# Decoder layer: attention, decayed context gating and top-one expert feed-forward

A Trainium2 kernel in raw Bass, and a series of changes to it. Each change is traced through the code, then its result is given.

Each tile holds two 64-token sequences on 128 partitions, and `steps` runs a six-stage software pipeline over the tiles: step `s` normalises tile `s + 1`, projects tile `s`, scores tile `s - 1`, finishes attention and the context term of tile `s - 2`, routes and runs the experts of tile `s - 3`, and adds the last residual of tile `s - 4`. The first and last steps are unrolled with Python integers, and the middle ones run in a `Fori` loop of four steps per trip with register-valued tile numbers. TensorE writes all matrix products and transposes to PSUM, ScalarE and VectorE evacuate them, GpSimd computes the reciprocal roots and the squared context, and the sync engine moves data through four-slot rings such as `X`, `C` and `O`. Every stage result has its own semaphore, which rises by one per tile, and `done(eng, name, t)` waits for the count `t + 1`. Negative integer tiles make `done` emit nothing.

## The inputs

The reference program's inputs, by name, type and shape:

~~~text
x: float32 [64, 64, 128]
ctx_1024: float32 [64, 64, 128]
L0_attn_w_qkv: float32 [128, 384]
L0_attn_b_qkv: float32 [384]
L0_attn_w_fc: float32 [128, 128]
L0_attn_b_fc: float32 [128]
L0_ffn_W1: float32 [128, 64]
L0_ffn_b1: float32 [64]
L0_ffn_W2: float32 [64, 8]
L0_ffn_b2: float32 [8]
L0_ffn_expert_W: float32 [8, 128, 128]
L0_ffn_expert_b: float32 [8, 128]
~~~

## The kernel

This version passes the check below.

~~~python
from contextlib import ExitStack
import numpy as np
import concourse.bass as bass
from concourse import mybir
ALU = mybir.AluOpType
ACT = mybir.ActivationFunctionType
F32 = mybir.dt.float32
F16 = mybir.dt.float16
BF16 = mybir.dt.bfloat16
AX_X = mybir.AxisListType.X
P = 128
T = 64
HEADS = 16
DEPTH = 8
QUADS = 4
EXPERTS = 8
HIDDEN = 64
RING = 4
EPS = 1e-5
SCALE = float(DEPTH) ** -0.5
VCOL = 2 * 2 * (DEPTH + 1)
VSTREAM = 96
PARTS = 3
def decoder_layer(nc, x, ctx_in, w_qkv, b_qkv, w_fc, b_fc, w1, b1, w2, b2, ew, eb, rope, ident, decay, first, out):
    tiles = x.shape[0] * x.shape[1] // P
    x_t = x.rearrange("(n b) t d -> n (b t) d", b=2)
    ctx_t = ctx_in.rearrange("(n b) t d -> n (b t) d", b=2)
    out_t = out.rearrange("(n b) t d -> n (b t) d", b=2)
    with ExitStack() as stack:
        def sb(name, shape, dt=F32):
            return stack.enter_context(nc.sbuf_tensor(name, shape, dt))
        def sem(name):
            return stack.enter_context(nc.semaphore(name))
        w_all = sb("w_all", [P, 3 * P])
        w_qk = sb("w_qk", [P, 2 * P])
        w_v = sb("w_v", [P, P])
        rot = sb("rot", [P, 4, P])
        b_all = sb("b_all", [1, 3 * P])
        b_rot = sb("b_rot", [1, 3 * P])
        rotb = sb("rotb", [1, 4, P])
        rope_sb = sb("rope_sb", [P, 2, P])
        bres = sb("bres", [1, 2, 4 * P])
        bias_part = sb("bias_part", [1, PARTS, 4 * P], BF16)
        bias_rows = sb("bias_rows", [PARTS, 4 * P], BF16)
        ones_rows = sb("ones_rows", [PARTS, P], BF16)
        b_fc_sb = sb("b_fc_sb", [1, P])
        wfc = sb("wfc", [P, P])
        w1_sb = sb("w1_sb", [P, HIDDEN])
        b1_sb = sb("b1_sb", [HIDDEN, 1])
        w2_sb = sb("w2_sb", [HIDDEN, EXPERTS])
        b2_sb = sb("b2_sb", [P, EXPERTS])
        first_sb = sb("first_sb", [P, EXPERTS])
        ew_sb = sb("ew_sb", [P, EXPERTS, P])
        eb_sb = sb("eb_sb", [PARTS * EXPERTS, P])
        ebr = sb("ebr", [PARTS * EXPERTS, 2, P])
        ebp = sb("ebp", [PARTS * EXPERTS, PARTS, P], BF16)
        eb_rows = sb("eb_rows", [PARTS * EXPERTS, P], BF16)
        id32 = sb("id32", [P, P])
        id16 = sb("id16", [P, P], F16)
        idb = sb("idb", [P, P], BF16)
        neg_id = sb("neg_id", [P, P], BF16)
        decay_sb = sb("decay_sb", [P, P])
        eps_sb = sb("eps_sb", [P, 1])
        half = sb("half", [P, 1])
        X = sb("X", [P, RING, P])
        C = sb("C", [P, RING, P])
        st = sb("st", [P, 3, 6])
        mv = sb("mv", [P, 3, 2, 2])
        ve = sb("ve", [P, 3, 1])
        rstd = sb("rstd", [P, 3, 2, 1])
        xn1 = sb("xn1", [P, 2, P])
        xT = sb("xT", [P, 2, P])
        parts = sb("parts", [P, 2, 2, HEADS, 4, DEPTH], F16)
        qkT = sb("qkT", [P, 2, 2, QUADS, P], F16)
        V = sb("V", [P, RING, 7 * VCOL + VSTREAM])
        mx = sb("mx", [P, 2, HEADS])
        mhi = sb("mhi", [P, 2, HEADS], BF16)
        mlo = sb("mlo", [P, 2, HEADS], BF16)
        E = sb("E", [P, 2, 2 * 512])
        ET = sb("ET", [P, 2, 8, P])
        rec = sb("rec", [P, HEADS])
        att = sb("att", [P, P])
        attT = sb("attT", [P, P])
        x1 = sb("x1", [P, 2, P])
        kv = sb("kv", [P, 2, P])
        gated = sb("gated", [P, P])
        x2 = sb("x2", [P, RING, P])
        xn3 = sb("xn3", [P, 2, P])
        x3T = sb("x3T", [P, 2, P])
        hT = sb("hT", [HIDDEN, P])
        lg = sb("lg", [P, EXPERTS])
        top = sb("top", [P, 2])
        pick = sb("pick", [P, EXPERTS])
        mask = sb("mask", [P, 2, PARTS, EXPERTS], BF16)
        maskT = sb("maskT", [PARTS * EXPERTS, P], BF16)
        xm = sb("xm", [P, EXPERTS, P])
        O = sb("O", [P, RING, P])
        ps_s = stack.enter_context(nc.psum_tensor("ps_s", [P, 2, 512], F32))
        ps_t = stack.enter_context(nc.psum_tensor("ps_t", [P, 2, 512], F32))
        ps_p = stack.enter_context(nc.psum_tensor("ps_p", [P, 512], F32))
        ps_q = stack.enter_context(nc.psum_tensor("ps_q", [P, 1024], F16))
        ps_c = stack.enter_context(nc.psum_tensor("ps_c", [P, 512], F32))
        ps_d = stack.enter_context(nc.psum_tensor("ps_d", [P, 512], F32))
        ps_v = ps_q[:, 0:2 * P].bitcast(F32)
        x_in = [sem(f"x_in{u}") for u in range(RING)]
        c_in = [sem(f"c_in{u}") for u in range(RING)]
        o_out = [sem(f"o_out{u}") for u in range(RING)]
        w_in = sem("w_in")
        setup = sem("setup")
        pool_setup = sem("pool_setup")
        rows_in = sem("rows_in")
        names = ("st1 mv1 ve1 rstd1 xn1 xT_ps xT s_0 s_2 s_1 qk_ps v_ps hi lo_q lo_k dup_q dup_k v_up v_down qkT_ps qkT s_ps mx mhi mlo sm_ps "
                 "exp eT_ps eT_a eT_b pv_ps rec_a rec_b att_a att_b attT_ps attT kv rs_ps x1 st2 mv2 ve2 rstd2 "
                 "gated x2 st3 mv3 ve3 rstd3 xn3 x3T_ps x3T h_ps hT lg_ps lg top1 pick top2 mask maskT_ps maskT "
                 "mask_ps xm y_ps o").split()
        S = {n: sem("s_" + n) for n in names}
        def done(eng, name, t):
            if isinstance(t, int) and t < 0:
                return
            eng.wait_ge(S[name], t + 1)
        def has(t):
            return not isinstance(t, int) or 0 <= t < tiles
        def steps(eng, step):
            begin, end = 2 * RING, (tiles - 1) // RING * RING
            for s in range(-1, begin):
                step(s, s % RING)
            with eng.Fori(begin, end, RING) as s0:
                for u in range(RING):
                    step(s0 + u, u)
            for s in range(end, tiles + 4):
                step(s, s % RING)
        def ring_count(t, u, off):
            slot = (u - off) % RING
            if isinstance(t, int):
                return 16 * (t // RING + 1)
            return (t - slot) * (16 // RING) + 16
        weights = [
            (w_all[:, :], w_qkv), (b_all[:, :], b_qkv.rearrange("(a n) -> a n", a=1)),
            (rope_sb[:, :, :], rope.rearrange("(a c) n -> a c n", a=1).to_broadcast([P, 2, P])),
            (id32[:, :], ident), (b_fc_sb[:, :], b_fc.rearrange("(a n) -> a n", a=1)),
            (decay_sb[:, :], decay), (w1_sb[:, :], w1), (b1_sb[:, :], b1.rearrange("(n a) -> n a", a=1)),
            (w2_sb[:, :], w2), (b2_sb[:, :], b2.rearrange("(a n) -> a n", a=1).to_broadcast([P, EXPERTS])),
            (first_sb[:, :], first.rearrange("(a n) -> a n", a=1).to_broadcast([P, EXPERTS])),
        ]
        fc_rows = w_fc.rearrange("(g j d) n -> j g d n", j=4, d=DEPTH)
        weights += [(wfc[32 * j:32 * j + 32, :], fc_rows[j]) for j in range(4)]
        weights += [(eb_sb[EXPERTS * c:EXPERTS * c + EXPERTS, :], eb) for c in range(PARTS)]
        weights += [(ew_sb[:, :, :], ew.rearrange("e k n -> k e n"))]
        W_ALL = 16 * len(weights)
        MOVES = 2 * PARTS
        SETUP = 2 + 2 * RING + 4 + 12 + 4 + 15
        block = stack.enter_context(nc.Block())
        @block.sync
        def _(sp):
            def step(s, u):
                z, o = s + 1, s - 4
                if has(z) and not (isinstance(z, int) and z < RING):
                    done(sp, "x1", z - RING)
                    sp.dma_start(X[:, z_slot(u), :], x_t[bass.ds(z, 1)].rearrange("a p d -> p (a d)")).then_inc(
                        x_in[z_slot(u)], 16)
                    done(sp, "kv", z - RING)
                    sp.dma_start(C[:, z_slot(u), :], ctx_t[bass.ds(z, 1)].rearrange("a p d -> p (a d)")).then_inc(
                        c_in[z_slot(u)], 16)
                if has(o):
                    done(sp, "o", o)
                    sp.dma_start(out_t[bass.ds(o, 1)].rearrange("a p d -> p (a d)"), O[:, u, :]).then_inc(
                        o_out[u], 16)
            def z_slot(u):
                return (u + 1) % RING
            sp.dma_start(X[:, 0, :], x_t[0]).then_inc(x_in[0], 16)
            for dst, src in weights[:4]:
                sp.dma_start(dst, src).then_inc(w_in, 16)
            for t in range(1, RING):
                sp.dma_start(X[:, t, :], x_t[t]).then_inc(x_in[t], 16)
            for dst, src in weights[4:]:
                sp.dma_start(dst, src).then_inc(w_in, 16)
            for t in range(RING):
                sp.dma_start(C[:, t, :], ctx_t[t]).then_inc(c_in[t], 16)
            sp.wait_ge(setup, SETUP)
            for c in range(PARTS):
                sp.dma_start(bias_rows[c:c + 1, :], bias_part[0:1, c, :]).then_inc(rows_in, 16)
                sp.dma_start(eb_rows[EXPERTS * c:EXPERTS * c + EXPERTS, :], ebp[0:EXPERTS, c, :]).then_inc(rows_in, 16)
            steps(sp, step)
            for u in range(RING):
                sp.wait_ge(o_out[u], 16 * (tiles // RING))
        @block.gpsimd
        def _(pool):
            nc.gpsimd.memset(half[:, :], -0.5).then_inc(pool_setup, 1)
            nc.gpsimd.memset(eps_sb[:, :], EPS).then_inc(pool_setup, 1)
            pool.wait_ge(pool_setup, 2)
            def step(s, u):
                z, a, c = s + 1, s, s - 2
                p_z, p_a, p_c = (u + 1) % 2, u % 2, u % 2
                def root(n, t, p):
                    done(pool, f"mv{n}", t)
                    nc.gpsimd.tensor_tensor(ve[:, n - 1, :], mv[:, n - 1, p, 1:2], eps_sb[:, :],
                                            ALU.add).then_inc(S[f"ve{n}"], 1)
                    done(pool, f"ve{n}", t)
                    nc.gpsimd.tensor_tensor(rstd[:, n - 1, p, :], ve[:, n - 1, :], half[:, :],
                                            ALU.pow).then_inc(S[f"rstd{n}"], 1)
                if has(z):
                    root(1, z, p_z)
                if has(c):
                    pool.wait_ge(c_in[(u - 2) % RING], ring_count(c, u, 2))
                    done(pool, "rs_ps", c - 2)
                    cc = C[:, (u - 2) % RING, :]
                    nc.gpsimd.tensor_tensor(kv[:, p_c, :], cc, cc, ALU.mult).then_inc(S["kv"], 1)
                if has(c):
                    root(2, c, p_c)
                    root(3, c, p_c)
            steps(pool, step)
        @block.vector
        def _(dve):
            v = nc.vector
            count = 0
            def link(ins):
                nonlocal count
                count += 1
                ins.then_inc(setup, 1)
                dve.wait_ge(setup, count)
            for slot in range(2):
                link(v.memset(V[:, 2 * slot:2 * slot + 2, :], 0.0))
            for half_ in range(2):
                ones = V[64 * half_:64 * half_ + 64, :, 0:8 * VCOL].rearrange(
                    "p r (g b h f) -> p r g b h f", b=2, h=2, f=DEPTH + 1)
                for r in range(RING):
                    i = v.memset(ones[:, r, :, :, half_, DEPTH], 1.0)
                    if r < RING - 1:
                        i.then_inc(setup, 1)
                        count += 1
                    else:
                        link(i)
            link(v.memset(ones_rows[:, :], 1.0))
            dve.wait_ge(w_in, W_ALL)
            link(v.tensor_copy(id16[:, :], id32[:, :]))
            link(v.tensor_copy(idb[:, :], id32[:, :]))
            link(v.tensor_scalar(neg_id[:, :], id32[:, :], -1.0, None, ALU.mult))
            w_pairs = w_all[:, 0:2 * P].rearrange("p (m e) -> p e m", e=2)
            r_pairs = w_qk[:, :].rearrange("p (m e) -> p e m", e=2)
            b_pairs = b_all[:, 0:2 * P].rearrange("p (m e) -> p e m", e=2)
            br_pairs = b_rot[:, 0:2 * P].rearrange("p (m e) -> p e m", e=2)
            for src, dst, r, n in ((w_pairs, r_pairs, rot, P), (b_pairs, br_pairs, rotb, 1)):
                for q, (e, cs) in enumerate(((0, 0), (1, 1), (0, 1), (1, 0))):
                    link(v.tensor_tensor(r[:, q, :], src[:, e, :], rope_sb[0:n, cs, :], ALU.mult))
                link(v.tensor_tensor(dst[:, 0, :], r[:, 0, :], r[:, 1, :], ALU.subtract))
                link(v.tensor_tensor(dst[:, 1, :], r[:, 2, :], r[:, 3, :], ALU.add))
            for h2 in range(2):
                for src, dst in ((w_all[:, 2 * P:], w_v[:, :]), (b_all[:, 2 * P:], b_rot[:, 2 * P:])):
                    s_ = src.rearrange("p (g h j d) -> p h j g d", g=2, h=2, j=4)[:, h2]
                    d_ = dst.rearrange("p (h j g d) -> p h j g d", g=2, h=2, j=4)[:, h2]
                    link(v.tensor_copy(d_, s_))
            def split(whole, res, part):
                link(v.tensor_copy(part(0), whole))
                link(v.tensor_tensor(res(0), whole, part(0), ALU.subtract))
                link(v.tensor_copy(part(1), res(0)))
                link(v.tensor_tensor(res(1), res(0), part(1), ALU.subtract))
                link(v.tensor_copy(part(2), res(1)))
            split(b_rot[:, :], lambda i: bres[:, i, 0:3 * P], lambda i: bias_part[:, i, 0:3 * P])
            split(b_fc_sb[:, :], lambda i: bres[:, i, 3 * P:], lambda i: bias_part[:, i, 3 * P:])
            split(eb_sb[:, :], lambda i: ebr[:, i, :], lambda i: ebp[:, i, :])
            assert count == SETUP, count
            def step(s, u):
                z, a, b, c, d, o = s + 1, s, s - 1, s - 2, s - 3, s - 4
                p_z, p_a, p_b, p_c, p_d = (u + 1) % 2, u % 2, (u + 1) % 2, u % 2, (u + 1) % 2
                def stats(n, t, p, src):
                    v.bn_stats(st[:, n - 1, :], src).then_inc(S[f"st{n}"], 1)
                    done(dve, f"st{n}", t)
                    dve.nop(nofuse=True)
                    v.bn_aggr(mv[:, n - 1, p, :], st[:, n - 1, :]).then_inc(S[f"mv{n}"], 1)
                if has(o):
                    done(dve, "y_ps", o)
                    if not isinstance(o, int):
                        dve.wait_ge(o_out[u], (o - u) * (16 // RING))
                    elif o >= RING:
                        dve.wait_ge(o_out[u], 16 * (o // RING))
                    v.tensor_tensor(O[:, u, :], ps_d[:, 0:P], x2[:, u, :], ALU.add).then_inc(S["o"], 1)
                if has(z):
                    dve.wait_ge(x_in[(u + 1) % RING], ring_count(z, u, -1))
                    stats(1, z, p_z, X[:, (u + 1) % RING, :])
                if has(b):
                    done(dve, "s_ps", b)
                    v.tensor_reduce(mx[:, p_b, :], ps_s[:, :, :].rearrange("p k (h t) -> p (k h) t", t=T), AX_X,
                                    ALU.max).then_inc(S["mx"], 1)
                    done(dve, "mx", b)
                    v.tensor_copy(mhi[:, p_b, :], mx[:, p_b, :]).then_inc(S["mhi"], 1)
                    done(dve, "mhi", b)
                    v.tensor_tensor(mlo[:, p_b, :], mx[:, p_b, :], mhi[:, p_b, :], ALU.subtract).then_inc(S["mlo"], 1)
                if has(z):
                    done(dve, "rstd1", z)
                    v.tensor_scalar(xn1[:, p_z, :], X[:, (u + 1) % RING, :], mv[:, 0, p_z, 0:1], rstd[:, 0, p_z, :],
                                    ALU.subtract, ALU.mult).then_inc(S["xn1"], 1)
                if has(c):
                    done(dve, "pv_ps", c)
                    done(dve, "attT_ps", c - 1)
                    for row, (r_name, a_name) in enumerate((("rec_a", "att_a"), ("rec_b", "att_b"))):
                        lo, hi = T * row, T * row + T
                        got = ps_c[lo:hi, 0:8 * VCOL].rearrange("p (g b h f) -> p b g h f", b=2, h=2,
                                                                f=DEPTH + 1)[:, row]
                        v.reciprocal(rec[lo:hi, :].rearrange("p (g h) -> p g h", h=2),
                                     got[:, :, :, DEPTH]).then_inc(S[r_name], 1)
                        done(dve, r_name, c)
                        v.tensor_tensor(
                            att[lo:hi, :].rearrange("p (g h f) -> p g h f", h=2, f=DEPTH), got[:, :, :, 0:DEPTH],
                            rec[lo:hi, :].rearrange("p (g h) -> p g h", h=2).unsqueeze(3).to_broadcast(
                                [T, 8, 2, DEPTH]), ALU.mult).then_inc(S[a_name], 1)
                if has(a):
                    done(dve, "qk_ps", a)
                    done(dve, "hi", a)
                    for qk, (lo, dup) in enumerate((("lo_q", "dup_q"), ("lo_k", "dup_k"))):
                        mine = parts[:, p_a, qk]
                        v.tensor_tensor(mine[:, :, 2 - qk, :],
                                        ps_p[:, P * qk:P * qk + P].rearrange("p (h d) -> p h d", d=DEPTH),
                                        mine[:, :, 0, :], ALU.subtract).then_inc(S[lo], 1)
                    done(dve, "lo_q", a)
                    pairs = parts[:, p_a, 0].rearrange("p h (a c) d -> p h c a d", c=2)
                    v.tensor_copy(pairs[:, :, 1], pairs[:, :, 0]).then_inc(S["dup_q"], 1)
                    done(dve, "lo_k", a)
                    v.tensor_copy(parts[:, p_a, 1, :, 2:4, :], parts[:, p_a, 1, :, 0:2, :]).then_inc(S["dup_k"], 1)
                if has(d):
                    done(dve, "lg_ps", d)
                    v.tensor_tensor(lg[:, :], ps_d[:, 384:384 + EXPERTS], b2_sb[:, :], ALU.add).then_inc(S["lg"], 1)
                    done(dve, "lg", d)
                    v.tensor_reduce(top[:, 0:1], lg[:, :], AX_X, ALU.max).then_inc(S["top1"], 1)
                    done(dve, "top1", d)
                    v.scalar_tensor_tensor(out=pick[:, :], in0=lg[:, :], scalar=top[:, 0:1], in1=first_sb[:, :],
                                           op0=ALU.is_ge, op1=ALU.mult).then_inc(S["pick"], 1)
                    done(dve, "pick", d)
                    v.tensor_reduce(top[:, 1:2], pick[:, :], AX_X, ALU.max).then_inc(S["top2"], 1)
                    done(dve, "top2", d)
                    v.tensor_scalar(mask[:, p_d, :, :], pick[:, :].unsqueeze(1).to_broadcast([P, PARTS, EXPERTS]), top[:, 1:2], None, ALU.is_equal).then_inc(S["mask"], 1)
                if has(c):
                    done(dve, "rs_ps", c)
                    v.tensor_tensor(x1[:, p_c, :], ps_c[:, P:2 * P], X[:, (u - 2) % RING, :], ALU.add).then_inc(S["x1"], 1)
                    done(dve, "x1", c)
                    stats(2, c, p_c, x1[:, p_c, :])
                if has(d):
                    done(dve, "mask_ps", d)
                    done(dve, "x3T", d)
                    done(dve, "y_ps", d - 1)
                    v.tensor_tensor(xm[:, :, :], x3T[:, p_d, :].unsqueeze(1).to_broadcast([P, EXPERTS, P]),
                                    ps_t[:, :, :].rearrange("p k (e t) -> p (k e) t", t=P),
                                    ALU.mult).then_inc(S["xm"], 1)
                if has(c):
                    done(dve, "rs_ps", c)
                    done(dve, "mv2", c)
                    v.scalar_tensor_tensor(out=gated[:, :], in0=x1[:, p_c, :], scalar=mv[:, 1, p_c, 0:1],
                                           in1=ps_c[:, 2 * P:3 * P], op0=ALU.subtract,
                                           op1=ALU.mult).then_inc(S["gated"], 1)
                    done(dve, "gated", c)
                    done(dve, "rstd2", c)
                    v.scalar_tensor_tensor(out=x2[:, (u - 2) % RING, :], in0=gated[:, :], scalar=rstd[:, 1, p_c, :],
                                           in1=x1[:, p_c, :], op0=ALU.mult, op1=ALU.add).then_inc(S["x2"], 1)
                    done(dve, "x2", c)
                    stats(3, c, p_c, x2[:, (u - 2) % RING, :])
                if has(a):
                    done(dve, "qkT_ps", a)
                    done(dve, "s_ps", a - 2)
                    v.tensor_copy(qkT[:, p_a, :, :, :].rearrange("p q g t -> p (q g t)"), ps_q[:, :]).then_inc(S["qkT"], 1)
                if has(c):
                    done(dve, "rstd3", c)
                    v.tensor_scalar(xn3[:, p_c, :], x2[:, (u - 2) % RING, :], mv[:, 2, p_c, 0:1], rstd[:, 2, p_c, :],
                                    ALU.subtract, ALU.mult).then_inc(S["xn3"], 1)
                if has(b):
                    done(dve, "eT_ps", b)
                    done(dve, "pv_ps", b - 2)
                    v.tensor_copy(ET[:, p_b, 4:8, :].rearrange("p g t -> p (g t)"), ps_t[:, 1, :]).then_inc(S["eT_b"], 1)
            steps(dve, step)
        @block.scalar
        def _(act):
            sc = nc.scalar
            def step(s, u):
                a, b, c, d = s, s - 1, s - 2, s - 3
                p_a, p_b, p_c, p_d = u % 2, (u + 1) % 2, u % 2, (u + 1) % 2
                if has(a):
                    done(act, "xT_ps", a)
                    done(act, "v_ps", a - 2)
                    sc.copy(xT[:, p_a, :], ps_p[:, 0:P]).then_inc(S["xT"], 1)
                if has(d):
                    done(act, "x3T_ps", d)
                    done(act, "h_ps", d - 2)
                    done(act, "xm", d - 2)
                    sc.copy(x3T[:, p_d, :], ps_d[:, P:2 * P]).then_inc(S["x3T"], 1)
                if has(a):
                    done(act, "qk_ps", a)
                    done(act, "qkT_ps", a - 2)
                    sc.copy(parts[:, p_a, :, :, 0, :].rearrange("p q h d -> p (q h) d"),
                            ps_p[:, 0:2 * P].rearrange("p (h d) -> p h d", d=DEPTH)).then_inc(S["hi"], 1)
                    done(act, "v_ps", a)
                    done(act, "pv_ps", a - RING)
                    for h2, name in ((0, "v_up"), (1, "v_down")):
                        src = ps_v[64 * h2:64 * h2 + 64, :].rearrange("p (b g d) -> p b g d", b=2, d=DEPTH)
                        dst = V[64 * h2:64 * h2 + 64, u, 0:8 * VCOL].rearrange(
                            "p (g b h f) -> p h b g f", b=2, h=2, f=DEPTH + 1)[:, h2, :, :, 0:DEPTH]
                        sc.copy(dst, src).then_inc(S[name], 1)
                if has(b):
                    done(act, "sm_ps", b)
                    done(act, "eT_ps", b - 2)
                    sc.activation(E[:, p_b, :], ps_s[:, :, :].rearrange("p k n -> p (k n)"), ACT.Exp,
                                  scale=SCALE).then_inc(S["exp"], 1)
                if has(d):
                    done(act, "h_ps", d)
                    done(act, "lg_ps", d - 1)
                    sc.activation(hT[:, :], ps_d[0:HIDDEN, 2 * P:3 * P], ACT.Relu, bias=b1_sb[:, :]).then_inc(S["hT"], 1)
                if has(c):
                    done(act, "attT_ps", c)
                    done(act, "rs_ps", c - 1)
                    sc.copy(attT[:, :], ps_c[:, 0:P]).then_inc(S["attT"], 1)
                if has(d):
                    done(act, "maskT_ps", d)
                    done(act, "y_ps", d - 1)
                    sc.copy(maskT[:, :], ps_d[0:PARTS * EXPERTS, 448:512].bitcast(BF16)).then_inc(S["maskT"], 1)
                if has(b):
                    done(act, "eT_ps", b)
                    done(act, "pv_ps", b - 2)
                    sc.copy(ET[:, p_b, 0:4, :].rearrange("p g t -> p (g t)"), ps_t[:, 0, :]).then_inc(S["eT_a"], 1)
            act.wait_ge(w_in, W_ALL)
            steps(act, step)
        @block.tensor
        def _(pe):
            mm = nc.tensor.matmul
            def step(s, u):
                a, b, c, d = s, s - 1, s - 2, s - 3
                p_a, p_b, p_c, p_d = u % 2, (u + 1) % 2, u % 2, (u + 1) % 2
                if has(b):
                    done(pe, "qkT", b)
                    done(pe, "exp", b - 1)
                    for j in (0, 2, 1, 3):
                        rows = slice(32 * j, 32 * j + 32)
                        if j % 2:
                            done(pe, f"s_{j - 1}", b)
                        for g in range(QUADS):
                            for row in range(2):
                                t = slice(T * row, T * row + T)
                                at = 256 * (j % 2) + 64 * g
                                last = mm(ps_s[t, j // 2, at:at + T], qkT[rows, p_b, 0, g, t], qkT[rows, p_b, 1, g, t],
                                          start=(j in (0, 2) and g == 0), stop=False, skip_group_check=True)
                        if j < 3:
                            last.then_inc(S[f"s_{j}"], 1)
                    last.then_inc(S["s_ps"], 1)
                if has(a):
                    done(pe, "xn1", a)
                    done(pe, "lo_k", a - 1)
                    nc.tensor.transpose(ps_p[:, 0:P], xn1[:, p_a, :], id32[:, :]).then_inc(S["xT_ps"], 1)
                if has(d):
                    done(pe, "xn3", d)
                    done(pe, "o", d - 1)
                    nc.tensor.transpose(ps_d[:, P:2 * P], xn3[:, p_d, :], id32[:, :]).then_inc(S["x3T_ps"], 1)
                if has(c):
                    done(pe, "eT_a", c)
                    done(pe, "eT_b", c)
                    done(pe, "v_down", c)
                    done(pe, "gated", c - 1)
                    for g in range(8):
                        last = mm(ps_c[:, VCOL * g:VCOL * g + VSTREAM], ET[:, p_c, g, :],
                                  V[:, (u - 2) % RING, VCOL * g:VCOL * g + VSTREAM], start=True, stop=True)
                    last.then_inc(S["pv_ps"], 1)
                if has(a):
                    done(pe, "xT", a)
                    mm(ps_p[:, 0:2 * P], xT[:, p_a, :], w_qk[:, :], start=True, stop=False)
                    mm(ps_p[:, 0:2 * P], ones_rows[:, :], bias_rows[:, 0:2 * P], start=False,
                       stop=True).then_inc(S["qk_ps"], 1)
                    done(pe, "qkT", a - 1)
                    for row in range(2):
                        for h2 in range(2):
                            dst = ps_v[T * h2:T * h2 + T, T * row:T * row + T]
                            mm(dst, xT[:, p_a, T * row:T * row + T], w_v[:, 64 * h2:64 * h2 + 64], start=True,
                               stop=False)
                            last = mm(dst, ones_rows[:, 0:T], bias_rows[:, 2 * P + 64 * h2:2 * P + 64 * h2 + 64],
                                      start=False, stop=True)
                    last.then_inc(S["v_ps"], 1)
                if has(b):
                    done(pe, "mlo", b)
                    for k in range(2):
                        for m in (mhi, mlo):
                            last = mm(ps_s[:, k, :], neg_id[:, :],
                                      m[:, p_b, 8 * k:8 * k + 8].unsqueeze(2).to_broadcast([P, 8, T]), start=False,
                                      stop=(m is mlo), skip_group_check=True)
                    last.then_inc(S["sm_ps"], 1)
                if has(d):
                    done(pe, "x3T", d)
                    mm(ps_d[0:HIDDEN, 2 * P:3 * P], w1_sb[:, :], x3T[:, p_d, :], start=True,
                       stop=True).then_inc(S["h_ps"], 1)
                if has(c):
                    done(pe, "att_b", c)
                    nc.tensor.transpose(ps_c[:, 0:P], att[:, :], id32[:, :]).then_inc(S["attT_ps"], 1)
                if has(a):
                    done(pe, "dup_k", a)
                    done(pe, "v_down", a)
                    for qk in range(2):
                        for g in range(QUADS):
                            at = P * (QUADS * qk + g)
                            src = parts[:, p_a, qk, 4 * g:4 * g + 4, :, :].rearrange("p h a d -> p (h a d)")
                            last = nc.tensor.transpose(ps_q[:, at:at + P], src, id16[:, :])
                    last.then_inc(S["qkT_ps"], 1)
                if has(d):
                    done(pe, "hT", d)
                    mm(ps_d[:, 384:384 + EXPERTS], hT[:, :], w2_sb[:, :], start=True, stop=True).then_inc(S["lg_ps"], 1)
                if has(c):
                    done(pe, "attT", c)
                    mm(ps_c[:, P:2 * P], attT[:, :], wfc[:, :], start=True, stop=False)
                    mm(ps_c[:, P:2 * P], ones_rows[:, :], bias_rows[:, 3 * P:4 * P], start=False, stop=True)
                    done(pe, "kv", c)
                    mm(ps_c[:, 2 * P:3 * P], decay_sb[:, :], kv[:, p_c, :], start=True, stop=True).then_inc(S["rs_ps"], 1)
                if has(d):
                    done(pe, "mask", d)
                    nc.tensor.transpose(ps_d[0:PARTS * EXPERTS, 448:512].bitcast(BF16),
                                        mask[:, p_d].rearrange("p c e -> p (c e)"), idb[:, :]).then_inc(S["maskT_ps"], 1)
                    if has(c):
                        done(pe, "eT_a", c)
                        done(pe, "eT_b", c)
                    for e in range(EXPERTS):
                        last = mm(ps_t[:, e // 4, P * (e % 4):P * (e % 4) + P],
                                  mask[:, p_d, 0, e:e + 1].to_broadcast([P, P]), idb[:, :], start=True, stop=True)
                    last.then_inc(S["mask_ps"], 1)
                if has(b):
                    done(pe, "exp", b)
                    done(pe, "xm", b - 2)
                    done(pe, "eT_b", b - 1)
                    for g in range(8):
                        last = nc.tensor.transpose(ps_t[:, g // 4, P * (g % 4):P * (g % 4) + P],
                                                   E[:, p_b, P * g:P * g + P], id32[:, :])
                    last.then_inc(S["eT_ps"], 1)
                if has(d):
                    done(pe, "xm", d)
                    done(pe, "maskT", d)
                    for e in range(EXPERTS):
                        mm(ps_d[:, 0:P], xm[:, e, :], ew_sb[:, e, :], start=(e == 0), stop=False)
                    mm(ps_d[:, 0:P], maskT[:, :], eb_rows[:, :], start=False, stop=True).then_inc(S["y_ps"], 1)
            pe.wait_ge(setup, SETUP)
            pe.wait_ge(rows_in, 16 * MOVES)
            steps(pe, step)
_INS = ["x", "ctx_1024", "L0_attn_w_qkv", "L0_attn_b_qkv", "L0_attn_w_fc", "L0_attn_b_fc", "L0_ffn_W1", "L0_ffn_b1",
        "L0_ffn_W2", "L0_ffn_b2", "L0_ffn_expert_W", "L0_ffn_expert_b"]
def tables():
    inv_freq = (1.0 / 10000.0 ** (np.arange(0, DEPTH, 2, dtype=np.float32) / DEPTH)).astype(np.float32)
    freqs = np.arange(HEADS, dtype=np.float32)[:, None] * inv_freq[None, :]
    rope = np.stack([np.tile(np.cos(freqs).reshape(-1), 2), np.tile(np.sin(freqs).reshape(-1), 2)]).astype(np.float32)
    t = np.arange(P)
    lag = t[None, :] - t[:, None]
    decay = np.where((lag >= 0) & (t[None, :] // T == t[:, None] // T), 0.9 ** np.maximum(lag, 0), 0.0)
    return {"rope": rope, "ident": np.eye(P, dtype=np.float32), "decay": decay.astype(np.float32),
            "first": np.arange(EXPERTS, 0, -1).astype(np.float32)}
def kernel(**inputs):
    import numpy as _np
    import concourse.bacc as _bacc
    from concourse import mybir as _mybir
    from concourse.bass_utils import run_bass_kernel_spmd as _run
    nc = _bacc.Bacc("TRN2", target_bir_lowering=False, num_devices=1)
    arrays, args = {}, []
    for name, a in [(n, inputs[n]) for n in _INS] + list(tables().items()):
        a = _np.ascontiguousarray(a)
        arrays[f"in_{name}_dram"] = a
        args.append(nc.dram_tensor(f"in_{name}_dram", a.shape, _mybir.dt.from_np(a.dtype), kind="ExternalInput").ap())
    shape = inputs["x"].shape
    args.append(nc.dram_tensor("out_0_dram", shape, _mybir.dt.float32, kind="ExternalOutput").ap())
    decoder_layer(nc, *args)
    r = _run(nc, [arrays], core_ids=[0])
    return r.results[0]["out_0_dram"]
~~~

## The check

Each version is built for the chip and then run in the instruction-level simulator with its race detector on. The run must end, and the outputs must be finite and agree with the reference within bounds. A version can fail by a data race (a PSUM bank conflict among them), a semaphore race, a deadlock, NaN or inf, wrong values, a read of memory that it has not written, or a refusal by the build. The simulator fills memory that was never written with NaN and refuses most reads of bytes that still belong to an earlier tile.

## Change 1, to the kernel above

~~~diff
--- before.py
+++ after.py
@@ -110,7 +110,7 @@
         pool_setup = sem("pool_setup")
         rows_in = sem("rows_in")
         names = ("st1 mv1 ve1 rstd1 xn1 xT_ps xT s_0 s_2 s_1 qk_ps v_ps hi lo_q lo_k dup_q dup_k v_up v_down qkT_ps qkT s_ps mx mhi mlo sm_ps "
-                 "exp eT_ps eT_a eT_b pv_ps rec_a rec_b att_a att_b attT_ps attT kv rs_ps x1 st2 mv2 ve2 rstd2 "
+                 "exp eT_ps eT_a eT_b pv_ps rec_a rec_b att_a att_b attT_ps attT fc_ps kv rs_ps x1 st2 mv2 ve2 rstd2 "
                  "gated x2 st3 mv3 ve3 rstd3 xn3 x3T_ps x3T h_ps hT lg_ps lg top1 pick top2 mask maskT_ps maskT "
                  "mask_ps xm y_ps o").split()
         S = {n: sem("s_" + n) for n in names}
@@ -121,13 +121,13 @@
         def has(t):
             return not isinstance(t, int) or 0 <= t < tiles
         def steps(eng, step):
-            begin, end = 2 * RING, (tiles - 1) // RING * RING
-            for s in range(-1, begin):
+            for s in range(-1, RING):
                 step(s, s % RING)
-            with eng.Fori(begin, end, RING) as s0:
+            whole = (tiles - 1 - RING) // RING
+            with eng.Fori(RING, RING + whole * RING, RING) as s0:
                 for u in range(RING):
                     step(s0 + u, u)
-            for s in range(end, tiles + 4):
+            for s in range(RING + whole * RING, tiles + 4):
                 step(s, s % RING)
         def ring_count(t, u, off):
             slot = (u - off) % RING
~~~

The change adds an unused semaphore name, `fc_ps`, and rewrites `steps` so that the static prologue ends at step `RING - 1` and the `Fori` loop begins at `RING` instead of `2 * RING`. Two things are to be checked: whether the prologue, loop and tail together run every step exactly once, and whether each register-valued wait in the loop's first pass, `done(act, "h_ps", d - 2)` included, asks for the right count.

The prologue `range(-1, RING)` runs steps -1 to 3, the loop starts at 4, and the tail starts at `RING + whole * RING`. With `whole = (tiles - 1 - RING) // RING` that start equals `(tiles - 1) // RING * RING`, the old `end`. Trips of four unrolled steps fill the range between, so each step from -1 to `tiles + 3` runs once. The last loop step is at most `tiles - 2`, so `z = s + 1` names a real tile although `has` returns True for every register.

In the first pass `s0` is 4, which gives z = 5, a = 4, c = 2, d = 1 and o = 0 at its first step, so every stage has a tile. `done(act, "h_ps", d - 2)` asks for -1 + 1 = 0 and holds at once, which is right because no earlier user exists; the `xm` wait beside it does the same, and no other `done` in the pass gets a negative tile. `done(act, "pv_ps", a - RING)` asks for 1. The `o_out[u]` wait is `(o - u) * (16 // RING)` = 0 for all four `O` slots, none of them stored yet. `ring_count` for z = 5 is (5 - 1) * 4 + 16 = 32, the second load of `X` slot 1.

Verdict: it passes the check.

Result: the version passed the check.

## Change 2, to the kernel above

~~~diff
--- before.py
+++ after.py
@@ -193,7 +193,7 @@
                 p_z, p_a, p_c = (u + 1) % 2, u % 2, u % 2
                 def root(n, t, p):
                     done(pool, f"mv{n}", t)
-                    nc.gpsimd.tensor_tensor(ve[:, n - 1, :], mv[:, n - 1, p, 1:2], eps_sb[:, :],
+                    nc.gpsimd.tensor_scalar(ve[:, n - 1, :], mv[:, n - 1, p, 1:2], EPS, None,
                                             ALU.add).then_inc(S[f"ve{n}"], 1)
                     done(pool, f"ve{n}", t)
                     nc.gpsimd.tensor_tensor(rstd[:, n - 1, p, :], ve[:, n - 1, :], half[:, :],
@@ -265,7 +265,6 @@
                 def stats(n, t, p, src):
                     v.bn_stats(st[:, n - 1, :], src).then_inc(S[f"st{n}"], 1)
                     done(dve, f"st{n}", t)
-                    dve.nop(nofuse=True)
                     v.bn_aggr(mv[:, n - 1, p, :], st[:, n - 1, :]).then_inc(S[f"mv{n}"], 1)
                 if has(o):
                     done(dve, "y_ps", o)
~~~

The change computes `ve` on GpSimd with `tensor_scalar` and the immediate `EPS` instead of `tensor_tensor` with `eps_sb`, and removes the `dve.nop(nofuse=True)` that stood before `bn_aggr` in `stats`. Two things are to be checked: whether `bn_aggr` reads `st` only after `bn_stats` has finished writing it, and whether `ve` holds variance plus `EPS` before the `ALU.pow` instruction reads it.

In `stats`, `bn_stats` writes `st[:, n - 1, :]` and raises `st{n}` by one per tile. `done(dve, f"st{n}", t)` waits for `t + 1`, the count that this tile's `bn_stats` supplies, and `bn_aggr` is issued after it. The Trainium skill's page "VectorE: DVE Perf Modes" states that a semaphore between two Vector instructions removes the stale same-engine read. The removed `nop` signalled nothing and touched no data, so the read of `st` stays ordered by the wait.

On GpSimd, `done(pool, f"mv{n}", t)` precedes the new `tensor_scalar`, whose input `mv[:, n - 1, p, 1:2]` is the variance that `bn_aggr` wrote with the same `p`. Its immediate `EPS` is the value that was stored in `eps_sb`. The instruction still carries `.then_inc(S[f"ve{n}"], 1)`, and `done(pool, f"ve{n}", t)` waits for that count before the `ALU.pow` reads `ve`.

The single `ve` column per `n` is rewritten only after the next `mv{n}`. VectorE reaches that `bn_aggr` after waiting on `rstd{n}` of the earlier tile, which the `ALU.pow` raises, so the old value has been consumed.

Verdict: it passes the check.

Result: the version passed the check.

## Change 3, to the kernel above

~~~diff
--- before.py
+++ after.py
@@ -439,7 +439,7 @@
                     last.then_inc(S["s_ps"], 1)
                 if has(a):
                     done(pe, "xn1", a)
-                    done(pe, "lo_k", a - 1)
+                    done(pe, "v_down", a - 1)
                     nc.tensor.transpose(ps_p[:, 0:P], xn1[:, p_a, :], id32[:, :]).then_inc(S["xT_ps"], 1)
                 if has(d):
                     done(pe, "xn3", d)
~~~

The change makes the TensorE transpose of `xn1` into `ps_p` wait on `v_down` of the previous tile instead of on `lo_k` of the previous tile. Two things are to be checked: whether every read of the previous tile's `ps_p`, by the `hi`, `lo_q` and `lo_k` instructions, is complete before the transpose writes, and whether `v_down` can reach the awaited count without depending on that transpose.

Take the transpose of tile k. The previous tile's `ps_p` is read by ScalarE's `hi` copy and by VectorE's `lo_q` and `lo_k` subtractions. Both subtractions follow `done(dve, "hi", a)`; `dup_q` follows `done(dve, "lo_q", a)`, and `dup_k` then follows `done(dve, "lo_k", a)`. In its step for tile k - 1, TensorE waits at `done(pe, "dup_k", a)` for count k before the `ps_q` transposes. That wait passes only after all three reads of `ps_p` are complete, and it stands earlier in TensorE's stream than the transpose of tile k. The earlier `xT` copy is covered by `done(pe, "xT", a)` of the same step.

The new wait `done(pe, "v_down", a - 1)` asks for count k, and the `h2` = 1 copy raises `v_down` once per tile. That copy of tile k - 1 needs `v_ps` of tile k - 1 and `pv_ps` of tile k - 5, which TensorE issues in steps k - 1 and k - 3. TensorE has also waited for this same count at `done(pe, "v_down", a)` in step k - 1. The wait is therefore already met when it is reached, and no circle through the new transpose exists. For tile 0, `done` emits nothing.

Verdict: it passes the check.

Result: the version passed the check.

## Change 4, on top of change 1

~~~diff
--- before.py
+++ after.py
@@ -110,7 +110,7 @@
         pool_setup = sem("pool_setup")
         rows_in = sem("rows_in")
         names = ("st1 mv1 ve1 rstd1 xn1 xT_ps xT s_0 s_2 s_1 qk_ps v_ps hi lo_q lo_k dup_q dup_k v_up v_down qkT_ps qkT s_ps mx mhi mlo sm_ps "
-                 "exp eT_ps eT_a eT_b pv_ps rec_a rec_b att_a att_b attT_ps attT fc_ps kv rs_ps x1 st2 mv2 ve2 rstd2 "
+                 "exp eT_ps eT_a eT_b pv_ps rec_a rec_b att_a att_b attT_ps attT kv rs_ps x1 st2 mv2 ve2 rstd2 "
                  "gated x2 st3 mv3 ve3 rstd3 xn3 x3T_ps x3T h_ps hT lg_ps lg top1 pick top2 mask maskT_ps maskT "
                  "mask_ps xm y_ps o").split()
         S = {n: sem("s_" + n) for n in names}
@@ -265,7 +265,7 @@
                 def stats(n, t, p, src):
                     v.bn_stats(st[:, n - 1, :], src).then_inc(S[f"st{n}"], 1)
                     done(dve, f"st{n}", t)
-                    dve.nop(nofuse=True)
+                    dve.drain()
                     v.bn_aggr(mv[:, n - 1, p, :], st[:, n - 1, :]).then_inc(S[f"mv{n}"], 1)
                 if has(o):
                     done(dve, "y_ps", o)
~~~

The change removes the name `fc_ps` from the semaphore list and, in `stats`, replaces `dve.nop(nofuse=True)` between the wait on `st{n}` and `bn_aggr` with `dve.drain()`. Two things are to be checked: whether no wait or increment refers to `fc_ps`, and whether `bn_aggr` reads `st` only after `bn_stats` has finished writing it, with `dve.drain()` between the wait and the read.

`S` is built from `names`, and the diff takes `fc_ps` out of that list. The first output-projection matmul into `ps_c[:, P:2 * P]` and its bias matmul carry no increment; the following `decay_sb` matmul raises `rs_ps`. The waits use that name: `x1` follows `done(dve, "rs_ps", c)`, and the `attT` copy follows `done(act, "rs_ps", c - 1)`. The formatted names expand to `st`, `mv`, `ve` and `rstd` with 1 to 3 and to `s_0`, `s_1`, `s_2`, all of which remain among the 67 entries, so every lookup resolves.

In `stats`, `bn_stats` raises `st{n}` once per tile and `done(dve, f"st{n}", t)` waits for `t + 1`, so `bn_stats` has completed before the sequence passes that line. `dve.drain()` comes next and `bn_aggr` after it. The Trainium skill's page "PSUM — Partial Sum Buffer" states that a drain waits for the engine to go fully idle, so it can only strengthen the order already set by the semaphore.

The drain waits for earlier Vector work alone. All of it was issued past its own waits, and none of it needs the `bn_aggr` that follows, so the drain ends and `mv{n}` rises as before.

Verdict: it passes the check.

Result: the version passed the check.
